# A change to a kernel

A Trainium2 kernel in raw Bass. Each change is traced through the code before it is run; then its result is given, and at the end why.

## The inputs

From the reference program:

~~~python
kernel_name = 'mk_adaln_ffn_d1_seqx_r2_9d275b'
~~~

The reference program's inputs, by name, type and shape:

~~~text
x: float32 [16, 512, 512]
fside_16xSxS_0: float32 [16, 512, 512]
cond_64: float32 [16, 64]
mask_BxS_bk0: bool [16, 512]
L0_cond_g_in: float32 [512]
L0_cond_null_attn_bias: float32 [16]
L0_cond_Wq: float32 [512, 1024]
L0_cond_Wkv: float32 [512, 128]
L0_cond_Wo: float32 [1024, 512]
L0_cond_g_out: float32 [512]
L0_ffn_norm_weight: float32 [512]
L0_ffn_router_weight: float32 [16, 512]
L0_ffn_router_bias: float32 [16]
L0_ffn_fc1_weight: float32 [16, 2048, 512]
L0_ffn_fc1_bias: float32 [16, 2048]
L0_ffn_fc2_weight: float32 [16, 512, 2048]
L0_ffn_fc2_bias: float32 [16, 512]
~~~

## The kernel

This version passes the check below. Parts that the changes do not touch are left out, as marked.

~~~python
from contextlib import ExitStack
import concourse.bass as bass
import concourse.mybir as mybir
from concourse.alu_op_type import AluOpType as ALU
F32 = mybir.dt.float32
F32R = mybir.dt.float32r
BF16 = mybir.dt.bfloat16
I32 = mybir.dt.int32
U32 = mybir.dt.uint32
U8 = mybir.dt.uint8
I16 = mybir.dt.int16
U16 = mybir.dt.uint16
ACT = mybir.ActivationFunctionType
AX_X = mybir.AxisListType.X
P = 128
B, S, D = 16, 512, 512
H, DH = 16, 64
E, F = 16, 2048
N = B * S
NT = N // P
QT = S // P
KD = D // P
KO = H * DH // P
CAP = N // E
CT = CAP // P
# ... lines 26 to 30 left out
MASKED = -1e30
NONE = NT
# ... lines 33 to 35 left out
EP = E + 2
# ... lines 37 to 53 left out
    def __init__(self, eng, sem, base=0):
        self.eng, self.sem, self.base, self.n = eng, sem, base, 0
    def inc(self, instruction):
        instruction.then_inc(self.sem, 1)
        self.n += 1
    def wait(self):
        self.eng.wait_ge(self.sem, self.base + self.n)
# ... lines 61 to 67 left out
def alone(eng, passed):
    eng.sem_inc(passed, 1)
def make_lists(nc, ctx, io, keep):
    with ExitStack() as scope:
        def sb(name, shape, dt=F32):
            return scope.enter_context(nc.sbuf_tensor("lists_" + name, shape, dt))
        def sem(name):
            return ctx.enter_context(nc.semaphore("lists_" + name))
# ... lines 76 to 182 left out
                step.inc(nc.vector.tensor_scalar(keep["unseen"][:, :], seen[:, :], -1.0, 1.0, ALU.mult, ALU.add))
# ... lines 184 to 223 left out
def attend(nc, ctx, io, keep):
    with ExitStack() as scope:
        def sb(name, shape, dt=F32):
            return scope.enter_context(nc.sbuf_tensor("attend_" + name, shape, dt))
        signals = keep["signals"]
        cleared = [s for name in list(ATTEND_SIGNALS)[:CLEARED] for s in signals[name]]
        def sem(name):
            return signals[name][0]
# ... lines 232 to 268 left out
        bank = [scope.enter_context(nc.psum_tensor(f"attend_bank{n}", [P, 512], F32)) for n in range(8)]
# ... lines 270 to 308 left out
        null_in, begun, passed = sem("null_in"), sem("begun"), sem("passed")
        CONSTANTS = 9
        ident, half = keep["ident"], keep["half"]
# ... lines 312 to 330 left out
        with nc.Block() as block:
# ... lines 332 to 843 left out
            def _(pe):
# ... lines 845 to 881 left out
                def products(n, b):
# ... lines 883 to 885 left out
                    for t in range(2):
                        place = slice(DH - t * DH, 3 * DH - t * DH)
                        heads = slice(8 * b + t, 8 * b + 8, 2)
                        last = matmul3(nc, b_pv[b][:, :], (v_hi[:, place], v_lo[:, place]),
# ... lines 890 to 895 left out
                def project(n):
# ... lines 897 to 900 left out
                    for k in range(KO):
                        last = matmul3(nc, b_o[:, :], (oT_hi[:, k, :], oT_lo[:, k, :]),
# ... lines 903 to 906 left out
                def logits(n):
                    done(pe, xnT_copied, n)
                    for k in range(KD):
                        last = nc.tensor.matmul(b_lg[:, 0:E], xnT[:, k, :], keep["router_wT"][:, k, :],
# ... lines 911 to 1068 left out
def route_and_experts(nc, ctx, io, keep):
    HALF = CAP // 2
# ... lines 1071 to 1075 left out
    J = NT // (P // E)
    L = P // E
    W = J * P
    HW = W // 2
    ROUNDS = 16
    HALVES = ROUNDS // 2
    CUT = 384
# ... lines 1083 to 1089 stand in the diff
            return scope.enter_context(nc.sbuf_tensor("experts_" + name, shape, dt))
        def sem(name):
            return ctx.enter_context(nc.semaphore("experts_" + name))
# ... lines 1093 to 1112 left out
        b2 = sb("b2_sb", [P, D])
        pos_a = sb("pos_a", [P, EP, NT], BF16)
        pos_b = sb("pos_b", [P, EP, NT], BF16)
# ... lines 1116 to 1128 stand in the diff
        chosen_sum = sb("chosen_sum", [P, CT])
        none_chosen = sb("none_chosen", [P, CT])
        next_weight = sb("next_weight", [P, CT])
        weight = sb("weight", [P, CT])
        warm = sb("warm", [P, 1])
        rows = sb("rows", [P, CT, D])
        y = sb("y_out", [P, CT, D])
        b_a, b_b, b_c = bank("b_a"), bank("b_b"), bank("b_c")
        b_y = [bank(f"b_y{c}") for c in range(CT)]
        b_turn = bank("b_turn")
# ... lines 1139 to 1160 left out
        base = sb("base", [P, 1])
        found = [sb("found_hi", [P, 1]), sb("found_lo", [P, 1])]
        share = sb("share", [P, 1])
        same_r, same_h, ident_r = [h_lo[:, 0, 0, n * P:(n + 1) * P] for n in range(3)]
        same_i, same, before = p1_copy[:, 0:P].bitcast(I32), p1_copy[:, P:2 * P], p5_copy[:, 0:P]
        tile_id = sb("tile_id", [P, NT])
# ... lines 1167 to 1172 stand in the diff
        val_turned, val_ready, key_ready, low_ready = sem("val_turned"), sem("val_ready"), sem("key_ready"), sem("low_ready")
        iota_ready, same_int, same_ready, before_ready = (
            sem("iota_ready"), sem("same_int"), sem("same_ready"), sem("before_ready"))
        counted_d, counted_a, summed = sem("counted_d"), sem("counted_a"), sem("summed")
        limit_ready, next_limit_ready, met_ready = sem("limit_ready"), sem("next_limit_ready"), sem("met_ready")
        shifted, exp_ready = sem("shifted"), sem("exp_ready")
        gt_ranked, eq_ranked, gt_summed, eq_summed = (
            sem("gt_ranked"), sem("eq_ranked"), sem("gt_summed"), sem("eq_summed"))
# ... lines 1181 to 1187 stand in the diff
        lg_by_row = lg.rearrange("p (j l e) -> p j l e", l=L, e=E)
        high = key.bitcast(I16).rearrange("p (w two) -> p w two", two=2)[:, :, 1]
# ... lines 1190 to 1199 left out
        s_done, w1_hi_done, w1_lo_done = sem("s_done"), sem("w1_hi_done"), sem("w1_lo_done")
# ... lines 1201 to 1205 left out
        hot_step, hot_ready, list_summed, name_ready, list_ready, list_moved = (
            sem("hot_step"), sem("hot_ready"), sem("list_summed"), sem("name_ready"), sem("list_ready"),
            sem("list_moved"))
        meta_in, rows_in, rows_id_ready, next_ready = sem("meta_in"), sem("rows_in"), sem("rows_id_ready"), sem("next_ready")
        ids_ready, weight_ready = sem("ids_ready"), sem("weight_ready")
        x_turned, x_raw_ready, t_ready = sem("x_turned"), sem("x_raw_ready"), sem("t_ready")
        x_hi_ready, x_lo_ready = sem("x_hi_ready"), sem("x_lo_ready")
        passed, x_copied = sem("passed"), sem("x_copied")
        def side_of(tensor, side, blocks):
            return tensor[:, bass.ds(side, 1), blocks, :, :].rearrange("p o b k t -> p (o b k t)")
        with nc.Block() as block:
            @block.sync
            def _(sp):
                def load_w1(chunk, slot):
                    sp.dma_start(w1_raw[:, slot, :, :].rearrange("p b n -> p (b n)"),
                                 io["w1"][bass.ds(chunk, 1), :, :].rearrange("o p n -> p (o n)"))\
                        .then_inc(w1_in[slot], 16)
                def load_w2(chunk, slot):
                    sp.dma_start(w2_raw[:, slot, :], io["w2"][bass.ds(chunk, 1), :, :].rearrange("o p n -> p (o n)"))\
                        .then_inc(w2_in[slot], 16)
                def load_b2(e):
                    sp.wait_ge(y_based, CT + e * CT)
                    sp.dma_start(b2[:, :], io["b2"][bass.ds(e, 1), :].to_broadcast([P, D])).then_inc(b2_in, 16)
                load_w1(0, 0)
                sp.dma_start(b1[:, :, :], io["b1"]).then_inc(b1_in, 16)
                load_w1(1, 1)
                load_w2(0, 0)
                load_w2(1, 1)
                sp.dma_start(io["out"].rearrange("(a n) d -> a (n d)", a=16),
# ... lines 1235 to 1247 stand in the diff
                    for q in range(1, Q + 1):
                        if q == 4:
                            load_b2(e)
                        sp.wait_ge(w1_lo_done, 2 * (e * Q + q + 2))
                        load_w1(e * Q + (q + 3), (q + 1) % 2)
                        sp.wait_ge(w2_lo_done, e * Q + q + 1)
                        load_w2(e * Q + (q + 2), q % 2)
                last = E - 1
                for q in range(1, Q):
# ... lines 1257 to 1259 left out
                    if g + 3 < G:
                        sp.wait_ge(w1_lo_done, 2 * (g + 2))
# ... lines 1262 to 1266 left out
            def _(pool):
                def weight_sums(turn, g, slot):
                    pool.wait_ge(w1_in[slot], (turn + 1) * 16)
                    if not (isinstance(g, int) and g < 2):
                        pool.wait_ge(w1_lo_done, (g - 1) * 2)
                    alone(pool, passed)
# ... lines 1273 to 1276 left out
                    pool.wait_ge(s_done, g * 4 + 1)
                    nc.gpsimd.tensor_tensor(s2, s1, a11, ALU.subtract).then_inc(s_done, 1)
# ... lines 1279 to 1306 stand in the diff
                            .then_inc(first_rows[c] if first else rows_in, 16)
                def keep_ids(n):
                    nc.gpsimd.tensor_copy(next_ids[:, :], ahead[:, TOKEN, :]).then_inc(next_ready, 1)
                def adopt(n):
                    pool.wait_ge(next_ready, 2 * (n + 1))
                    alone(pool, passed)
                    nc.gpsimd.tensor_copy(ids[:, :], next_ids[:, :]).then_inc(ids_ready, 1)
                    nc.gpsimd.tensor_copy(weight[:, :], next_weight[:, :]).then_inc(weight_ready, 1)
                    pool.wait_ge(weight_ready, n + 1)
                    pool.wait_ge(ids_ready, n + 1)
                    alone(pool, passed)
                def add_rows(n):
                    for c in range(CT):
                        pool.wait_ge(y_scaled, n * CT + c + 1)
                        alone(pool, passed)
                        pool.indirect_dma_start(io["out"], bass.IndirectOffsetOnAxis(ids[:, c:c + 1], 0), y[:, c, :],
                                                None, compute_op=ALU.add).then_inc(y_added, 16)
                pool.iota(same_i, [[1, P]], base=P, channel_multiplier=-1).then_inc(same_int, 1)
                pool.memset(zero, 0.0).then_inc(iota_ready, 1)
# ... lines 1326 to 1333 stand in the diff
                          allow_small_or_imprecise_dtypes=True).then_inc(iota_ready, 1)
                pool.iota(ids_b[:, :], [[2, LB]], base=1 - LB, channel_multiplier=0,
                          allow_small_or_imprecise_dtypes=True).then_inc(iota_ready, 1)
                pool.memset(pos_a[:, E:EP, :], -1.0).then_inc(iota_ready, 1)
                pool.memset(pos_b[:, E:EP, :], 0.0).then_inc(iota_ready, 1)
# ... lines 1339 to 1354 stand in the diff
                fetch_meta(0)
                keep_ids(0)
# ... lines 1357 to 1366 stand in the diff
                        if q == 7:
                            move_list(e + 2)
                        elif q == 8:
                            fetch_meta(e + 2)
                    add_rows(e)
# ... lines 1372 to 1377 stand in the diff
                pool.wait_ge(y_added, E * CT * 16)
                pool.wait_ge(meta_in, (E + 1) * CT * 16)
            @block.scalar
            def _(act):
                def split_w1_raw(turn, slot):
                    act.wait_ge(w1_in[slot], (turn + 1) * 16)
                    nc.scalar.activation(w1_hi[:, slot, 0:3, :], w1_raw[:, slot, 1:4, :], ACT.Copy).then_inc(w1_hi_done, 1)
                def split_w1_sums(g, slot):
                    act.wait_ge(s_done, (g + 1) * 4)
                    nc.scalar.activation(w1_hi[:, slot, 3:7, :], s_raw[:, slot, :, :], ACT.Copy)\
                        .then_inc(w1_hi_done, 1)
                def x_copy(n, k, source):
                    first = RAW_B12 if k < 2 else RAW_B22
                    act.wait_ge(x_turned, n * KD + k + 1)
# ... lines 1392 to 1394 left out
                def split_x_raw(n, side):
                    act.wait_ge(x_raw_ready, n * KD)
# ... lines 1397 to 1456 left out
                for a in range(2):
                    act.wait_ge(val_turned, a + 1)
                    nc.scalar.activation(val[:, a * HW:(a + 1) * HW], b_val[a][:, :], ACT.Copy).then_inc(val_ready, 1)
                act.wait_ge(key_ready, 2)
                for n in range(ROUNDS):
                    act.wait_ge(limit_ready, n + 1)
                    for k, cols, out in ((1, slice(0, W), slice(0, W)), (3, slice(CUT, W), slice(W, 2 * W - CUT))):
                        nc.scalar.activation(reached_a[:, out], searched(n)[:, cols], ACT.Sign, bias=limits(n)[:, k:k + 1],
                                             scale=-1.0, accum_out=count_a[:, k:k + 1]).then_inc(counted_a, 1)
                    if n == 1:
                        nc.scalar.activation(low, low_bits, ACT.Copy, scale=UNIT).then_inc(low_ready, 1)
# ... lines 1468 to 1470 left out
                    elif n == 8:
                        split_w1_raw(0, 0)
                    elif n == 9:
                        split_w1_sums(0, 0)
                    elif n == 10:
                        split_w1_raw(0, 1)
                    elif n == 11:
                        split_w1_sums(1, 1)
# ... lines 1479 to 1485 stand in the diff
                adopt_b1(0)
                act.wait_ge(x_turned, 1)
                first_raw(RAW_B11, b_b11[:, :])
                first_split(B11, b_b11[:, :])
                act.wait_ge(x_turned, 2)
                first_split(B21, b_b21[:, :])
                act.wait_ge(x_turned, 3)
                first_raw(RAW_B12, b_b12[:, :])
                act.wait_ge(x_turned, 4)
# ... lines 1495 to 1499 left out
                with act.Fori(0, E - 1) as e:
                    side = act.snap((e + 1) % 2)
                    for q in range(1, Q):
                        middle, end = (), ()
                        if q == 4:
                            middle = (lambda: x_copy(e + 1, 0, b_c),)
                            end = (lambda: x_copy(e + 1, 1, b_turn),)
                        elif q == 5:
                            middle = (lambda: x_copy(e + 1, 2, b_c),)
                            end = (lambda: x_copy(e + 1, 3, b_turn),)
                        elif q == 6:
                            middle = (lambda: split_x_raw(e + 1, side),)
                            end = (lambda: split_x_sums(e + 1, side),)
                        elif q == Q - 1:
                            end = (lambda: adopt_b1(e + 1),)
                        period(e, q, e * Q + q, e * (Q // 2) + q // 2, middle=middle, end=end)
                    period(e + 1, 0, e * Q + Q, e * (Q // 2) + Q // 2,
                           end=tuple(lambda c=c: scale_row(e, c) for c in range(CT)))
# ... lines 1518 to 1523 left out
            def _(dve):
                def split_w1(g, slot, part):
                    dve.wait_ge(w1_hi_done, g * 2 + part + 1)
                    of, source = ((slice(0, 3), w1_raw[:, slot, 1:4, :]), (slice(3, 7), s_raw[:, slot, :, :]))[part]
                    nc.vector.tensor_tensor(w1_lo[:, slot, of, :], source, f32(w1_hi[:, slot, of, :]), ALU.subtract)\
                        .then_inc(w1_lo_done, 1)
                def digit(of, n, tiles, times):
                    return of[:, bass.ds(n, 1), tiles].rearrange("p o t -> p t o")\
                        .to_broadcast([P, tiles.stop - tiles.start, times])
# ... lines 1533 to 1539 stand in the diff
                        nc.vector.tensor_tensor(hot_a[:, :, :], digit(pos_a, n, slice(0, NT), LA),
# ... lines 1541 to 1554 stand in the diff
                    nc.vector.tensor_tensor(hot_b[:, half, :], digit(pos_b, 0, half, LB),
                                            ids_b[:, :].unsqueeze(1).to_broadcast([P, NT // 2, LB]),
                                            ALU.is_equal).then_inc(first_hot, 1)
                    nc.vector.tensor_tensor(hot_a[:, half, :], digit(pos_a, 0, half, LA),
                                            ids_a[:, :].unsqueeze(1).to_broadcast([P, NT // 2, LA]),
                                            ALU.is_equal).then_inc(hot_ready, 1)
                    dve.wait_ge(first_hot, a + 1)
                    nc.vector.tensor_tensor(named[:, half, 0, :], hot_b[:, half, :],
                                            tile_ids[:, half].unsqueeze(2).to_broadcast([P, NT // 2, LB]),
                                            ALU.mult).then_inc(hot_ready, 1)
                def weigh(n):
                    dve.wait_ge(meta_in, (n + 1) * CT * 16)
                    nc.vector.tensor_reduce(chosen_sum[:, :], rows_meta[:, :, :], AX_X, ALU.add).then_inc(weight_step, 1)
                    dve.wait_ge(weight_step, n * 4 + 1)
                    nc.vector.tensor_scalar(none_chosen[:, :], chosen_sum[:, :], 0.0, None, ALU.is_equal).then_inc(weight_step, 1)
                    dve.wait_ge(weight_step, n * 4 + 2)
                    nc.vector.tensor_tensor(chosen_sum[:, :], chosen_sum[:, :], none_chosen[:, :], ALU.add).then_inc(weight_step, 1)
                    dve.wait_ge(weight_step, n * 4 + 3)
                    nc.vector.reciprocal(chosen_sum[:, :], chosen_sum[:, :]).then_inc(weight_step, 1)
                    dve.wait_ge(weight_step, n * 4 + 4)
                    if not (isinstance(n, int) and n == 0):
# ... lines 1576 to 1592 stand in the diff
                                            x_raw[:, RAW_B11:, :, :].rearrange("p b k t -> p (b k t)"),
                                            f32(side_of(x_hi, side, slice(B11, T1))), ALU.subtract).then_inc(x_lo_ready, 1)
                def split_x_sums(n, side):
                    dve.wait_ge(x_hi_ready, (n - 1) * 2 + 2)
                    nc.vector.tensor_tensor(side_of(x_lo, side, slice(T1, T4 + 1)),
                                            y[:, :, :].rearrange("p b n -> p (b n)"),
                                            f32(side_of(x_hi, side, slice(T1, T4 + 1))), ALU.subtract).then_inc(x_lo_ready, 1)
                def x_sum(out, k, left, right):
                    nc.vector.tensor_tensor(y[:, out - T1, k * HALF:(k + 1) * HALF], left, right, ALU.subtract)\
# ... lines 1602 to 1604 left out
                def first_sum(out, left, right):
                    nc.vector.tensor_tensor(y[:, out - T1, :], left, right, ALU.subtract).then_inc(t_ready, 2)
                def first_low(out, source, ready):
                    dve.wait_ge(first_hi, ready)
                    nc.vector.tensor_tensor(side_of(x_lo, 0, slice(out, out + 1)), source,
                                            f32(side_of(x_hi, 0, slice(out, out + 1))), ALU.subtract).then_inc(first_lo, 1)
                def x_first(n, k, source):
                    dve.wait_ge(x_raw_ready, (n - 1) * KD + k + 1)
                    x_sum(T1, k, source[:, 0:HALF], x_raw[:, RAW_B11, k, :])
                def x_others(n, k, source):
                    dve.wait_ge(x_raw_ready, (n - 1) * KD + k + 3)
# ... lines 1616 to 1661 left out
                soft = Count(dve, r_soft)
# ... lines 1663 to 1666 left out
                def shift(a):
                    soft.wait()
# ... lines 1669 to 1671 left out
                def total(a):
                    dve.wait_ge(exp_ready, 1)
                    t = tiles(a, 2)
                    soft.inc(nc.vector.tensor_reduce(row_sum[:, t], gate[:, t, :], AX_X, ALU.add))
                def invert():
                    soft.wait()
                    soft.inc(nc.vector.reciprocal(row_sum[:, :], row_sum[:, :]))
                def normalise(a):
                    soft.wait()
                    t = tiles(a, 4)
# ... lines 1682 to 1698 stand in the diff
                          13: (normalise, 2), 14: (normalise, 3), 15: (shares,)}
                def search(r):
# ... lines 1701 to 1703 left out
                    for k, cols, out in ((2, slice(0, W), slice(0, W)), (3, slice(0, CUT), slice(W, W + CUT))):
                        nc.vector.tensor_scalar(reached_d[:, out], data[:, cols], now[:, k:k + 1], None, ALU.is_ge, ALU.add,
                                                accum_out=count_d[:, k:k + 1]).then_inc(counted_d, 1)
                    if last_hi or last_lo:
                        nc.vector.tensor_scalar(base[:, :], now[:, 0:1], step_of(r) / 2, None, ALU.add).then_inc(next_limit_ready, 1)
                    else:
                        nc.vector.tensor_scalar(next_limit[:, :], ladder[:, :], step_of(r + 1), now[:, 0:1],
                                                ALU.mult, ALU.add).then_inc(next_limit_ready, 1)
# ... lines 1712 to 1770 left out
                nc.vector.scalar_tensor_tensor(flag_g, rank_g, b_gt[:, 0:1], greater, ALU.add, ALU.mult).then_inc(flag_ready, 1)
                dve.wait_ge(eq_summed, 1)
                for a in range(2):
                    cols = slice(a * HW, (a + 1) * HW)
                    nc.vector.scalar_tensor_tensor(flag_e[:, cols], rank_e[:, cols], b_eq[:, 0:1], equal[:, cols],
                                                   ALU.add, ALU.mult).then_inc(flag_ready, 1)
# ... lines 1777 to 1783 left out
                def chosen(a):
                    held = gate[:, tiles(a, 2), :].rearrange("p t e -> p (t e)")
                    nc.vector.scalar_tensor_tensor(held, b_pos[a][:, :], 0.0, held, ALU.is_lt, ALU.mult).then_inc(meta_ready, 1)
                first, others = slice(0, 1), slice(1, E)
                for a in range(2):
                    dve.wait_ge(pos_turned, a + 1)
                    step.inc(places(first, a))
                step.wait()
                soft.wait()
                digits(first)
# ... lines 1794 to 1800 stand in the diff
                    chosen(a)
                split_w1(0, 0, 1)
                step.wait()
                digits(others)
                for part in range(2):
                    split_w1(1, 1, part)
                hot(1, 0)
# ... lines 1808 to 1825 left out
                dve.sem_inc(y_based, CT)
                period(0, 0, ahead=False, end=(lambda: hot(1, 2),))
                def of_expert(e, side):
                    first = isinstance(e, int)
                    for q in range(1, Q):
                        middle, end = (), ()
                        if first and q == 1:
# ... lines 1833 to 1843 stand in the diff
                            end = (lambda: x_first(e + 1, 1, b_turn),)
                            if first:
                                end += (lambda: hot(e + 2, 2), lambda: hot(e + 2, 3))
                        elif q == 5:
                            middle = (lambda: x_others(e + 1, 0, b_c),)
                            end = (lambda: x_others(e + 1, 1, b_turn),)
                        elif q == 6:
                            middle = (lambda: name(e + 2),)
                            end = (lambda: split_x_raw(e + 1, side),)
                        elif q == 7:
                            middle = (lambda: split_x_sums(e + 1, side),)
                            if first:
                                end = (lambda: weigh(1),)
                        period(q, e * Q + q, middle=middle, end=end)
                    period(0, e * Q + Q, middle=(lambda: base_row(e, 0),),
                           end=tuple(lambda c=c: base_row(e, c) for c in range(1, CT)))
# ... lines 1860 to 1862 left out
                for q in range(1, Q):
                    period(q, (E - 1) * Q + q, ahead=q < Q - 1)
                for c in range(CT):
                    base_row(E - 1, c)
            @block.tensor
            def _(pe):
                def make_list(n):
                    first = isinstance(n, int) and n == 0
                    if not first:
                        pe.wait_ge(hot_ready, 4 + n)
                    for t in range(NT):
# ... lines 1874 to 1882 stand in the diff
                def turn(n, k, target):
                    if k == 0:
                        pe.wait_ge(rows_in, n * CT * 16)
                    for i, c in enumerate((2, 3, 0, 1)):
                        last = nc.tensor.transpose(target[:, i * P:(i + 1) * P], rows[:, c, k * P:(k + 1) * P],
                                                   keep["ident"][:, :])
                    last.then_inc(x_turned, 1)
                def product(target, slot, w, side, x, first, last_in):
                    for k in range(2):
                        cols = slice(k * P, (k + 1) * P)
# ... lines 1893 to 1895 left out
                        for i, (left, right) in enumerate(((left_hi, right_hi), (left_hi, right_lo), (left_lo, right_hi))):
                            last = nc.tensor.matmul(target[:, 0:HALF], left, right, start=first and k == 0 and i == 0,
                                                    stop=last_in and k == 1 and i == 2, skip_group_check=True)
                    last.then_inc(product_done, 1)
                def fc2(e, q, f, c):
                    slot = q % 2
                    if f == 0 and q == 0:
                        pe.wait_ge(y_based, e * CT + c + 1)
                    cols = slice(c * P, (c + 1) * P)
                    last = matmul3(nc, b_y[c][:, :], (h_hi[:, slot, f, cols], h_lo[:, slot, f, cols]),
# ... lines 1906 to 1917 left out
                def period(e, q, g, side, rows=None, after_c0=None, after_p4=None, turned=None):
# ... lines 1919 to 1948 left out
                    product(b_a, slot, A22, side, T4, False, True)
# ... lines 1950 to 1954 left out
                        fc2(*rows, 1, 3)
                def turn_next(n, k, g):
# ... lines 1957 to 1963 stand in the diff
                def list_after(n):
                    pe.wait_ge(t_ready, n * 8)
                    make_list(n)
                for j in range(J):
                    if j % 4 == 0:
                        pe.wait_ge(lg_ready, j // 4 + 1)
                    last = nc.tensor.transpose(b_val[j // 4][:, (j % 4) * P:(j % 4 + 1) * P],
                                               lg[:, j * P:(j + 1) * P], keep["ident"][:, :])
                    if j % 4 == 3:
                        last.then_inc(val_turned, 1)
                pe.wait_ge(same_ready, 3)
                for n in range(ROUNDS):
                    pe.wait_ge(counted_a, 2 * (n + 1))
                    nc.tensor.matmul(b_met[:, 0:4], same_h, count_a[:, :], start=True, stop=False)
# ... lines 1978 to 1984 stand in the diff
                nc.tensor.matmul(b_gt[:, 0:1], before, rank_g[:, W - 1:W], start=False, stop=True).then_inc(gt_summed, 1)
                nc.tensor.matmul(b_eq[:, 0:1], same, rank_g[:, W - 1:W], start=False, stop=False)
# ... lines 1987 to 1989 left out
                for j in range(J):
                    nc.tensor.matmul(b_pos[j // 4][:, (j % 4) * P:(j % 4 + 1) * P], flag_g[:, j * P:(j + 1) * P],
                                     ident_r, start=j % 4 == 0, stop=False, skip_group_check=True)
                for j in range(J):
                    if j % 4 == 0:
                        pe.wait_ge(flag_ready, j // 4 + 2)
                    last = nc.tensor.matmul(b_pos[j // 4][:, (j % 4) * P:(j % 4 + 1) * P], flag_e[:, j * P:(j + 1) * P],
                                            ident_r, start=False, stop=j % 4 == 3, skip_group_check=True)
                    if j % 4 == 3:
# ... lines 1999 to 2008 stand in the diff
                        last = nc.tensor.transpose(target[:, at:at + P], rows[:, c, k * P:(k + 1) * P], keep["ident"][:, :])
                        if c % 2 == 1 and k % 2 == 1:
                            last.then_inc(x_turned, 1)
                pe.wait_ge(w1_lo_done, 1)
                pe.wait_ge(first_lo, 1)
                product(b_a, 0, A11, 0, B11, True, False)
                pe.wait_ge(first_lo, 2)
                product(b_c, 0, A12, 0, B21, True, True)
                pe.wait_ge(w1_lo_done, 2)
# ... lines 2018 to 2031 left out
                def of_expert(e, side, next_side):
                    first = isinstance(e, int)
                    for q in range(1, Q):
                        after_c0, after_p4, turned = None, None, None
                        if first and q == 2:
                            after_c0 = lambda: make_list(1)
                        elif q in (4, 5):
                            after_c0 = lambda: turn_next(e + 1, (q - 4) * 2, e * Q + q)
                            if q == 5:
                                turned = lambda: pe.wait_ge(t_ready, (e + 1) * 8 + 1)
                            after_p4 = lambda: turn_next(e + 1, (q - 4) * 2 + 1, e * Q + q)
                        elif q == 6:
                            after_c0 = lambda: list_after(e + 2)
                            turned = lambda: pe.wait_ge(t_ready, (e + 1) * 8 + 5)
                        period(e, q, e * Q + q, side, (e, q - 1), after_c0, after_p4, turned)
                    period(e + 1, 0, e * Q + Q, next_side, (e, Q - 1))
# ... lines 2048 to 2056 left out
def program(nc, io):
    ctx = ExitStack()
    with ctx:
        def sb(name, shape, dt=F32):
            return ctx.enter_context(nc.sbuf_tensor(name, shape, dt))
        keep = {
            "ident": sb("ident", [P, P]),
            "logits": sb("logits", [P, NT + 1, E]),
            "unseen": sb("unseen_tiles", [P, NT]),
            "xn_filled": ctx.enter_context(nc.semaphore("xn_filled")),
            "xn_dram": nc.dram_tensor("xn_dram", [(NT + 1) * P, D], F32).ap(),
            "meta_dram": nc.dram_tensor("meta_dram", [N, E], F32).ap(),
            "weight_dram": nc.dram_tensor("weight_dram", [4 * KO, P], F32).ap(),
            "kl_dram": nc.dram_tensor("kl_dram", [NPAIR, KCOLS], I32).ap(),
# ... lines 2071 to 2134 left out
~~~

## The check

Each version is built for the chip and then run in the instruction-level simulator with its race detector on. The run must end, and the outputs must be finite and agree with the reference within bounds. A version can fail by a data race, a semaphore race, a deadlock, NaN or inf, wrong values, a read of memory that it has not written, or a refusal by the build. The simulator fills memory that was never written with NaN and refuses most reads of bytes that still belong to an earlier tile. The race detector takes semaphore waits and drains, with what follows from them, as order. Queue order serves between TensorE's matmuls and transposes, except in the row-tile case below; on another engine it does not order a compute instruction's write after an earlier compute instruction's read, whatever the distance. It also counts as data races, when nothing orders them, two engines on one PSUM bank and 32-partition quadrant, reads included; two matmuls from different row tiles of one tiling mode into one bank and quadrant; and two Pool instructions in which different Q7 cores both read or both write the same 16 partitions, the cores being counted from each operand's start partition. A wait on an engine's compute instruction covers its earlier compute instructions. Most reads of SBUF or PSUM bytes last written under another tensor's name are refused, padding included.

## Change 1, to the kernel above

~~~diff
--- before.py
+++ after.py
@@ -1083,7 +1083,7 @@
     UNIT = 2.0 ** -16
     LA, LB = 32, CAP // 32
     WHOLE = 1.5 * 2 ** 23
-    SOURCE, WEIGHT, TOKEN = range(3)
+    SOURCE, TOKEN = range(2)
     with ExitStack() as scope:
         scope.enter_context(nc.allow_low_precision(reason="counts are whole numbers up to 1024"))
         def sb(name, shape, dt=F32):
@@ -1116,13 +1116,17 @@
         ids_a = sb("ids_a", [P, LA], BF16)
         ids_b = sb("ids_b", [P, LB], BF16)
         tile_ids = sb("tile_ids", [P, NT], BF16)
-        from_ids = sb("from_ids", [P, NT], BF16)
         part_id = sb("part_id", [P, 1])
         hot_a = sb("hot_a", [P, NT, LA], BF16)
-        named = sb("named", [P, NT, 3, LB], BF16)
-        list_i = sb("list_i", [LA, LB // CT, 3, CT], I32)
+        named = sb("named", [P, NT, 2, LB], BF16)
+        list_i = sb("list_i", [LA, LB // CT, 2, CT], I32)
         name_f = sb("name_f", [LA, LB])
-        ahead = sb("ahead", [P, 3, CT], U32)
+        ahead = sb("ahead", [P, 2, CT], U32)
+        spread_to = sb("spread_to", [LA, LB // CT, P], BF16)
+        first_x = sb("first_x", [LA, 2, LB], BF16)
+        first_part_f = sb("first_part_f", [P, CT])
+        first_all = sb("first_all", [P, CT], I32)
+        name_all = sb("name_all", [LA, LB // CT, CT], I32)
         next_ids = sb("next_ids", [P, CT], U32)
         ids = sb("ids", [P, CT], U32)
         rows_meta = sb("rows_meta", [P, CT, E])
@@ -1167,6 +1171,7 @@
         source = sb("source", [P, NT])
         b_val, b_pos = b_y[0:2], b_y[2:4]
         b_met, b_gt, b_eq = b_a, b_b, b_c
+        b_spread = b_a
         b_b11, b_b21, b_b12, b_b22 = b_y[0], b_y[1], b_b, b_turn
         hot_b = zero.bitcast(BF16)[:, 0:NT * LB].rearrange("p (t b) -> p t b", b=LB)
         lg_ready = sem("lg_ready")
@@ -1181,7 +1186,9 @@
         flag_ready, pos_turned, meta_ready, meta_out = (
             sem("flag_ready"), sem("pos_turned"), sem("meta_ready"), sem("meta_out"))
         r_step, r_soft = sem("r_step"), sem("r_soft")
-        first_hot, first_from, first_part = sem("first_hot"), sem("first_from"), sem("first_part")
+        first_hot, first_part = sem("first_hot"), sem("first_part")
+        spread_ready, first_read, first_spread, first_taken, first_ids_ready = (
+            sem("spread_ready"), sem("first_read"), sem("first_spread"), sem("first_taken"), sem("first_ids_ready"))
         first_raw_ready, first_hi, first_lo, weight_step = sem("first_raw_ready"), sem("first_hi"), sem("first_lo"), sem("weight_step")
         first_rows = [sem(f"first_rows{c}") for c in range(CT)]
         by_row = keep["logits"][:, 0:NT, :].rearrange("p (l j) e -> p j l e", j=J)
@@ -1235,13 +1242,13 @@
                              io["x"].rearrange("(a n) d -> a (n d)", a=16)).then_inc(x_copied, 16)
                 sp.wait_ge(w1_lo_done, 2)
                 load_w1(2, 0)
+                sp.wait_ge(w1_lo_done, 4)
+                load_w1(3, 1)
                 sp.wait_ge(meta_ready, 2)
                 sp.wait_ge(x_turned, KD)
                 for n in range(L):
-                    sp.dma_start(keep["meta_dram"].rearrange("(p t) c -> p t c", t=NT)[:, n * J:(n + 1) * J, :],
+                    sp.dma_start(keep["meta_dram"].rearrange("(l j p) c -> p l j c", l=L, p=P)[:, n, :, :],
                                  gate[:, :, :].rearrange("p (j l) c -> p l j c", l=L)[:, n, :, :]).then_inc(meta_out, 16)
-                sp.wait_ge(w1_lo_done, 4)
-                load_w1(3, 1)
                 sp.wait_ge(w2_lo_done, 1)
                 load_w2(2, 0)
                 with sp.Fori(0, E - 1) as e:
@@ -1279,28 +1286,33 @@
                     pool.wait_ge(s_done, g * 4 + 3)
                     nc.gpsimd.tensor_tensor(s4, a12, s2, ALU.subtract).then_inc(s_done, 1)
                 def move_list(n):
-                    pool.wait_ge(list_ready, 3 * (n + 1))
+                    pool.wait_ge(meta_in, n * CT * 16)
+                    alone(pool, passed)
+                    pool.wait_ge(list_ready, 2 * n)
                     alone(pool, passed)
                     pool.dma_start(ahead[:, :, :].rearrange("p f c -> p (f c)"),
                                    list_i[:, :, :, :].rearrange("a q f c -> a (q f c)").bitcast(U32)).then_inc(list_moved, 16)
                 def fetch_meta(n):
-                    pool.wait_ge(list_moved, (n + 1) * 16)
-                    alone(pool, passed)
                     if isinstance(n, int) and n == 0:
                         pool.wait_ge(meta_out, 16 * L)
+                        pool.wait_ge(first_ids_ready, 2)
                     else:
+                        pool.wait_ge(list_moved, n * 16)
+                        alone(pool, passed)
                         pool.wait_ge(next_ready, 2 * n)
-                        alone(pool, passed)
+                    alone(pool, passed)
                     for c in range(CT):
                         pool.indirect_dma_start(rows_meta[:, c, :], None, keep["meta_dram"],
-                                                bass.IndirectOffsetOnAxis(ahead[:, WEIGHT, c:c + 1], 0)).then_inc(meta_in, 16)
+                                                bass.IndirectOffsetOnAxis(ahead[:, TOKEN, c:c + 1], 0)).then_inc(meta_in, 16)
                 def fetch_rows(n):
-                    pool.wait_ge(list_moved, (n + 1) * 16)
+                    first = isinstance(n, int) and n == 0
+                    if first:
+                        pool.wait_ge(first_ids_ready, 1)
+                    else:
+                        pool.wait_ge(list_moved, n * 16)
+                        alone(pool, passed)
+                        pool.wait_ge(x_turned, n * KD)
                     alone(pool, passed)
-                    first = isinstance(n, int) and n == 0
-                    if not first:
-                        pool.wait_ge(x_turned, n * KD)
-                        alone(pool, passed)
                     for c in range(CT):
                         pool.indirect_dma_start(rows[:, c, :], None, keep["xn_dram"],
                                                 bass.IndirectOffsetOnAxis(ahead[:, SOURCE, c:c + 1], 0))\
@@ -1326,8 +1338,6 @@
                 pool.memset(share[:, :], -(CAP + 1.0) / L).then_inc(iota_ready, 1)
                 pool.iota(tile_id[:, :], [[1, J], [J, L]], base=0, channel_multiplier=0,
                           allow_small_or_imprecise_dtypes=True).then_inc(iota_ready, 1)
-                pool.iota(tile_ids[:, :], [[1, J], [J, L]], base=0, channel_multiplier=0,
-                          allow_small_or_imprecise_dtypes=True).then_inc(iota_ready, 1)
                 pool.iota(part_id[:, :], [[1, 1]], base=0, channel_multiplier=1,
                           allow_small_or_imprecise_dtypes=True).then_inc(iota_ready, 1)
                 pool.iota(ids_a[:, :], [[1, LA]], base=0, channel_multiplier=0,
@@ -1339,16 +1349,12 @@
                 pool.wait_ge(same_ready, 1)
                 pool.affine_select(out=before, in_=same, compare_op=ALU.is_gt, fill=0.0, base=0,
                                    pattern=[[1, P]], channel_multiplier=-1).then_inc(before_ready, 1)
+                pool.memset(spread_to[:, :, :], 1.0).then_inc(spread_ready, 1)
+                pool.wait_ge(spread_ready, 1)
+                pool.affine_select(out=spread_to[:, :, :], in_=spread_to[:, :, :], compare_op=ALU.is_equal, fill=0.0, base=0,
+                                   pattern=[[-1, LB // CT], [1, P]], channel_multiplier=-(LB // CT)).then_inc(spread_ready, 1)
                 weight_sums(0, 0, 0)
                 weight_sums(0, 1, 1)
-                for a in range(2):
-                    half = slice(a * NT // 2, (a + 1) * NT // 2)
-                    pool.wait_ge(first_hot, a + 1)
-                    alone(pool, passed)
-                    nc.gpsimd.tensor_tensor(named[:, half, 1, :], hot_b[:, half, :],
-                                            from_ids[:, half].unsqueeze(2).to_broadcast([P, NT // 2, LB]),
-                                            ALU.mult).then_inc(first_from, 1)
-                move_list(0)
                 fetch_rows(0)
                 weight_sums(1, 2, 0)
                 weight_sums(1, 3, 1)
@@ -1357,10 +1363,12 @@
                 pool.wait_ge(x_copied, 16)
                 weight_sums(2, 4, 0)
                 move_list(1)
-                fetch_meta(1)
-                adopt(0)
-                with pool.Fori(0, E - 1) as e:
+                def of_expert(e):
+                    first = isinstance(e, int)
                     fetch_rows(e + 1)
+                    if first:
+                        fetch_meta(1)
+                        adopt(0)
                     keep_ids(e + 1)
                     for q in range(3, Q + 2):
                         weight_sums(e * (Q // 2) + (q + 2) // 2, e * Q + (q + 2), q % 2)
@@ -1372,6 +1380,9 @@
                     weight_sums(e * (Q // 2) + (Q + 4) // 2, e * Q + (Q + 4), 0)
                     pool.wait_ge(y_added, (e + 1) * CT * 16)
                     adopt(e + 1)
+                of_expert(0)
+                with pool.Fori(1, E - 1) as e:
+                    of_expert(e)
                 for q in range(3, Q - 2):
                     weight_sums((E - 1) * (Q // 2) + (q + 2) // 2, (E - 1) * Q + q + 2, q % 2)
                 add_rows(E - 1)
@@ -1479,7 +1490,7 @@
                 for a in range(2):
                     half = slice(a * NT // 2, (a + 1) * NT // 2)
                     act.wait_ge(first_hot, a + 1)
-                    nc.scalar.activation(named[:, half, 2, :], hot_b[:, half, :], ACT.Copy, scale=part_id[:, 0:1])\
+                    nc.scalar.activation(named[:, half, 1, :], hot_b[:, half, :], ACT.Copy, scale=part_id[:, 0:1])\
                         .then_inc(first_part, 1)
                 act.wait_ge(b1_in, 16)
                 nc.scalar.activation(warm[:, :], b1[:, 0, 0:1], ACT.Gelu).then_inc(passed, 1)
@@ -1533,7 +1544,7 @@
                 def hot(n, part):
                     if part == 0:
                         dve.wait_ge(list_summed, n)
-                        nc.vector.tensor_tensor(named[:, :, 2, :], digit(pos_b, n, slice(0, NT), LB),
+                        nc.vector.tensor_tensor(named[:, :, 1, :], digit(pos_b, n, slice(0, NT), LB),
                                                 ids_b[:, :].unsqueeze(1).to_broadcast([P, NT, LB]),
                                                 ALU.is_equal).then_inc(hot_step, 1)
                     elif part == 1:
@@ -1541,14 +1552,13 @@
                                                 ids_a[:, :].unsqueeze(1).to_broadcast([P, NT, LA]),
                                                 ALU.is_equal).then_inc(hot_step, 1)
                     elif part == 2:
-                        dve.wait_ge(hot_step, (n - 1) * 4 + 1)
-                        for f, numbers in ((0, tile_ids), (1, from_ids)):
-                            nc.vector.tensor_tensor(named[:, :, f, :], named[:, :, 2, :],
-                                                    numbers[:, :].unsqueeze(2).to_broadcast([P, NT, LB]),
-                                                    ALU.mult).then_inc(hot_step, 1)
+                        dve.wait_ge(hot_step, (n - 1) * 3 + 1)
+                        nc.vector.tensor_tensor(named[:, :, 0, :], named[:, :, 1, :],
+                                                tile_ids[:, :].unsqueeze(2).to_broadcast([P, NT, LB]),
+                                                ALU.mult).then_inc(hot_step, 1)
                     else:
-                        dve.wait_ge(hot_step, (n - 1) * 4 + 4)
-                        nc.vector.tensor_scalar(named[:, :, 2, :], named[:, :, 2, :], part_id[:, :], None,
+                        dve.wait_ge(hot_step, (n - 1) * 3 + 3)
+                        nc.vector.tensor_scalar(named[:, :, 1, :], named[:, :, 1, :], part_id[:, :], None,
                                                 ALU.mult).then_inc(hot_ready, 1)
                 def first_list(a):
                     half = slice(a * NT // 2, (a + 1) * NT // 2)
@@ -1576,17 +1586,30 @@
                         dve.wait_ge(weight_ready, n)
                     nc.vector.tensor_tensor(next_weight[:, :], rows_meta[:, :, bass.ds(n, 1)].rearrange("p c o -> p (c o)"),
                                             chosen_sum[:, :], ALU.mult).then_inc(next_ready, 1)
+                def name_first():
+                    dve.wait_ge(list_summed, 1)
+                    nc.vector.tensor_copy(first_x[:, :, :].rearrange("a f b -> a (f b)"), b_turn[0:LA, 0:2 * LB]).then_inc(first_read, 1)
+                    dve.wait_ge(first_spread, 1)
+                    nc.vector.tensor_copy(first_part_f[:, :], b_spread[:, CT:2 * CT]).then_inc(first_taken, 1)
+                    dve.wait_ge(first_taken, 1)
+                    nc.vector.scalar_tensor_tensor(ahead[:, SOURCE, :].bitcast(I32), b_spread[:, 0:CT], float(N), first_part_f[:, :],
+                                                   ALU.min, ALU.add).then_inc(first_ids_ready, 1)
+                    nc.vector.scalar_tensor_tensor(first_all[:, :], b_spread[:, 0:CT], 0.0, first_part_f[:, :],
+                                                   ALU.add, ALU.add).then_inc(first_taken, 1)
+                    dve.wait_ge(first_taken, 2)
+                    nc.vector.tensor_scalar(ahead[:, TOKEN, :].bitcast(I32), first_all[:, :], N - 1, None, ALU.bitwise_and)                        .then_inc(first_ids_ready, 1)
                 def name(n):
                     dve.wait_ge(list_summed, n + 1)
-                    nc.vector.tensor_copy(name_f[:, :], b_turn[0:LA, 2 * LB:3 * LB]).then_inc(name_ready, 1)
-                    dve.wait_ge(name_ready, n + 1)
-                    if not (isinstance(n, int) and n == 0):
-                        dve.wait_ge(list_moved, n * 16)
-                    tile, origin = [b_turn[0:LA, f * LB:(f + 1) * LB].rearrange("a (q c) -> a q c", c=CT) for f in range(2)]
+                    nc.vector.tensor_copy(name_f[:, :], b_turn[0:LA, LB:2 * LB]).then_inc(name_ready, 1)
+                    dve.wait_ge(name_ready, 2 * n - 1)
+                    if not (isinstance(n, int) and n == 1):
+                        dve.wait_ge(list_moved, (n - 1) * 16)
+                    tile = b_turn[0:LA, 0:LB].rearrange("a (q c) -> a q c", c=CT)
                     part = name_f[:, :].rearrange("a (q c) -> a q c", c=CT)
-                    for f, left, by, right in ((SOURCE, origin, P, part), (WEIGHT, part, NT, tile), (TOKEN, tile, P, part)):
-                        nc.vector.scalar_tensor_tensor(list_i[:, :, f, :], left, float(by), right, ALU.mult, ALU.add)\
-                            .then_inc(list_ready, 1)
+                    nc.vector.scalar_tensor_tensor(name_all[:, :, :], tile, 0.0, part, ALU.add, ALU.add).then_inc(name_ready, 1)
+                    nc.vector.scalar_tensor_tensor(list_i[:, :, SOURCE, :], tile, float(N), part, ALU.min, ALU.add)                        .then_inc(list_ready, 1)
+                    dve.wait_ge(name_ready, 2 * n)
+                    nc.vector.tensor_scalar(list_i[:, :, TOKEN, :], name_all[:, :, :], N - 1, None, ALU.bitwise_and)                        .then_inc(list_ready, 1)
                 def split_x_raw(n, side):
                     dve.wait_ge(x_hi_ready, (n - 1) * 2 + 1)
                     nc.vector.tensor_tensor(side_of(x_lo, side, slice(B11, T1)),
@@ -1682,17 +1705,15 @@
                     soft.inc(nc.vector.tensor_tensor(gate[:, t, :], gate[:, t, :], spread(row_sum[:, t], [P, NT // 4, E]),
                                                      ALU.mult))
                 def sources():
-                    dve.wait_ge(iota_ready, 9)
-                    soft.inc(nc.vector.tensor_scalar(source[:, :], tile_id[:, :], -1.0, float(NONE), ALU.mult, ALU.add))
-                    soft.wait()
-                    soft.inc(nc.vector.tensor_tensor(source[:, :].rearrange("p (j l) -> p j l", l=L),
-                                                     source[:, :].rearrange("p (j l) -> p j l", l=L),
-                                                     keep["unseen"][:, :].rearrange("p (l j) -> p j l", j=J), ALU.mult))
+                    dve.wait_ge(iota_ready, 8)
+                    soft.inc(nc.vector.scalar_tensor_tensor(source[:, :].rearrange("p (j l) -> p j l", l=L),
+                                                            keep["unseen"][:, :].rearrange("p (l j) -> p j l", j=J), float(NONE),
+                                                            tile_id[:, :].rearrange("p (j l) -> p j l", l=L), ALU.mult, ALU.add))
                 def from_where():
                     soft.wait()
-                    soft.inc(nc.vector.tensor_tensor(from_ids[:, :], source[:, :], tile_id[:, :], ALU.add))
+                    soft.inc(nc.vector.tensor_scalar(tile_ids[:, :], source[:, :], float(P), None, ALU.mult))
                 def shares():
-                    dve.wait_ge(iota_ready, 9)
+                    dve.wait_ge(iota_ready, 8)
                     soft.inc(nc.vector.tensor_scalar(ids_b[:, :], ids_b[:, :], 1.0 / (2 * LB), None, ALU.mult))
                 beside = {0: (highest, 0), 1: (highest, 1), 2: (shift, 0), 3: (shift, 1), 4: (shift, 2), 5: (shift, 3), 6: (sources,), 7: (from_where,),
                           8: (total, 0), 9: (total, 1), 10: (invert,), 11: (normalise, 0), 12: (normalise, 1),
@@ -1794,7 +1815,7 @@
                 for a in range(2):
                     first_list(a)
                 split_w1(0, 0, 0)
-                name(0)
+                name_first()
                 for a in range(2):
                     step.inc(places(others, a))
                 for a in range(2):
@@ -1833,11 +1854,15 @@
                             middle = (lambda: hot(1, 1),)
                             end = (lambda: hot(1, 3),)
                         elif first and q == 2:
-                            middle = (lambda: weigh(0), lambda: name(1))
-                        elif q == (3 if first else 2):
+                            middle = (lambda: name(1), lambda: weigh(0))
+                        elif first and q == 3:
                             end = (lambda: hot(e + 2, 0), lambda: hot(e + 2, 1))
-                        elif not first and q == 3:
+                        elif q == 1:
+                            end = (lambda: hot(e + 2, 0),)
+                        elif q == 2:
                             middle = (lambda: weigh(e + 1),)
+                            end = (lambda: hot(e + 2, 1),)
+                        elif q == 3:
                             end = (lambda: hot(e + 2, 2), lambda: hot(e + 2, 3))
                         elif q == 4:
                             middle = (lambda: x_first(e + 1, 0, b_c),)
@@ -1874,9 +1899,8 @@
                         if first and t % (NT // 2) == 0:
                             half = t // (NT // 2) + 1
                             pe.wait_ge(hot_ready, 2 * half)
-                            pe.wait_ge(first_from, half)
                             pe.wait_ge(first_part, half)
-                        last = nc.tensor.matmul(b_turn[0:LA, 0:3 * LB], hot_a[:, t, :],
+                        last = nc.tensor.matmul(b_turn[0:LA, 0:2 * LB], hot_a[:, t, :],
                                                 named[:, t, :, :].rearrange("p f b -> p (f b)"),
                                                 start=(t == 0), stop=(t == NT - 1))
                     last.then_inc(list_summed, 1)
@@ -1957,7 +1981,7 @@
                     if k % 2 == 0:
                         pe.wait_ge(sum_done, g * 3 + 1)
                     elif k == 1:
-                        pe.wait_ge(list_ready, 3 * (n + 1))
+                        pe.wait_ge(list_ready, 2 * n)
                     else:
                         pe.wait_ge(t_ready, n * 8 + 2)
                     turn(n, k, b_c if k % 2 == 0 else b_turn)
@@ -1978,7 +2002,7 @@
                     pe.wait_ge(counted_d, 2 * (n + 1))
                     nc.tensor.matmul(b_met[:, 0:4], same_r, count_d[:, :], start=False, stop=True).then_inc(summed, 1)
                 pe.wait_ge(before_ready, 1)
-                pe.wait_ge(iota_ready, 9)
+                pe.wait_ge(iota_ready, 8)
                 nc.tensor.matmul(b_gt[:, 0:1], same, share[:, :], start=True, stop=False)
                 nc.tensor.matmul(b_eq[:, 0:1], same, share[:, :], start=True, stop=False)
                 pe.wait_ge(gt_ranked, 1)
@@ -1999,10 +2023,14 @@
                         last.then_inc(pos_turned, 1)
                 pe.sem_inc(fc2_done, 1)
                 make_list(0)
+                pe.wait_ge(spread_ready, 2)
+                pe.wait_ge(first_read, 1)
+                for n in range(LB // CT):
+                    last = nc.tensor.matmul(b_spread[:, 0:2 * CT], spread_to[:, n, :], first_x[:, :, n * CT:(n + 1) * CT],
+                                            start=n == 0, stop=n == LB // CT - 1)
+                last.then_inc(first_spread, 1)
                 for c in range(CT):
                     pe.wait_ge(first_rows[c], 16)
-                    if c == 2:
-                        pe.wait_ge(list_ready, 3)
                     for k in range(KD):
                         target = ((b_b11, b_b21), (b_b12, b_b22))[c // 2][k // 2]
                         at = (k % 2) * HALF + (c % 2) * P
~~~

### Trace

1. Hunks in order.
- Fields shrink to SOURCE=0, TOKEN=1.
- `from_ids` goes; `named`, `list_i`, `ahead` hold 2 fields; new `spread_to`, `first_x`, `first_part_f`, `first_all`, `name_all`.
- `b_spread = b_a`.
- `first_from` goes; five new semaphores.
- SP: `load_w1(3, 1)` moves before the meta stores; `meta_dram` is laid out `(l j p)`.
- Pool: `move_list` waits `meta_in` and `list_ready` 2n; fetches wait `first_ids_ready` or `list_moved` 16n.
- The `tile_ids` iota goes.
- `spread_to` is built; the Pool `named` products and `move_list(0)` go.
- Pool expert 0 is peeled, with `fetch_meta(1)` and `adopt(0)` inside.
- ACT writes `named` field 1.
- `hot` makes 3 `hot_step` increments.
- `name_first` is new; `name` is rewritten.
- `sources`, `from_where`, `iota_ready` 8.
- DVE schedule of `hot`, `weigh`, `name`.
- PE: narrower list matmul, `list_ready` 2n, spread matmuls, the `list_ready` 3 wait removed.

2. Sizes and values. N=8192, NT=64, CAP=512, CT=4, LA=32, LB=16, J=8, L=8. `source` = unseen·64 + tile, times 128, at most 127·128; 127 fits bf16's 8 significant bits. `first_x` gets such values and partition ids up to 127, both exact. SOURCE = min(128·t', 8192) + part, at most 8319, inside the 65·128 = 8320 rows of `xn_dram`. TOKEN = (128·t' + part) & 8191 = 128·tile + part. The meta row (l·8 + j)·128 + p equals 128·tile + p, since `tile_id` at (j,l) is j + 8l. The indices agree.

3. Spread. The select keeps p − q − 4a = 0 for `spread_to[a, q, p]`. Output partition p = 4a+q receives `first_x[a, f, 4q+c]` in column 4f+c. The old DMA put `list_i[a, q]` (16 words per a over 4 partitions) on partition 4a+q: the same mapping. Operands are bf16, K=32 from partition 0, output [128, 8] fp32 with start on n=0. The memset and select are separated by `spread_ready` 1, and PE waits 2.

4. Bank `b_a`. Earlier it is `b_gt`'s neighbour `b_met`, read in the search rounds; PE's `flag_ready` waits on later DVE work cover those DVE reads. The spread is a 32-row matmul after full-row ones; PE waits `first_read` 1, which follows DVE's `list_summed` 1 wait, so earlier matmuls have completed. Next writer: `product(b_a, 0, A11, ...)` after `first_rows[c]` 16. Those DMAs follow `first_ids_ready` 1 only. Question: is the `first_all` instruction, which reads `b_spread[:, 0:CT]` after the SOURCE write, ordered before that product? PE also waits `first_lo` 1, from DVE's `first_low`, which needs ACT's work on turned rows and so comes after `name_first` on DVE. A wait on a DVE instruction covers earlier ones, which closes it.

5. Removed `list_ready` 3 wait at c == 2. It guarded `b_turn` (= `b_b22`) against DVE reads. The only read now is the `first_x` copy, and PE waits `first_read` 1 before any transpose.

6. Operand legality. Each `scalar_tensor_tensor` has at most one PSUM tensor input, as the Trainium skill page "PSUM — Partial Sum Buffer" requires. The bitwise_and runs int32 to int32 with an integer immediate, exact in raw-bit mode per the Trainium skill page on DVE scalar operands and raw-bit mode. Same-engine reads: `first_taken` 1 and 2, `name_ready` 2n−1 and 2n. `name(0)` is gone, so `name(1)` takes `name_ready` to 1, 2; `name(16)` to 31, 32. `name_all` rewrite at n+1 follows the `list_moved` 16n wait, which follows `list_ready` 2n; `name_f` rewrite follows `list_summed` n+2, behind `turn_next`'s `list_ready` wait.

7. Counts. `iota_ready`: `zero`, `share`, `tile_id`, `part_id`, `ids_a`, `ids_b`, `pos_a`, `pos_b` = 8, matching. `list_moved`: `move_list(n)` brings 16n, n=1..16. `list_ready` is 2n after `name(n)`. `hot_step`: n=1 gives part 0 →1, part 1 →2, part 2 →3; part 3 waits 3.

8. New `hot` order for n=1: `hot(1,0)`, `hot(1,2)` (waits 1, gives 2), `hot(1,1)` (3), `hot(1,3)` waits 3. For later n: 0, 1, 2, 3. `hot(e+2,0)` at q=1 waits `list_summed` e+2, given by `list_after(e+1)` in the previous expert's q=6. No cycle.

9. `ahead` write against Pool readers. `move_list(1)` overwrites `ahead`. Readers of list 0: `fetch_rows(0)` DMAs, `fetch_meta(0)` DMAs, `keep_ids(0)`.
- `fetch_meta(0)`: `meta_in` 64 wait closes it.
- `fetch_rows(0)`: `list_ready` 2 follows `list_summed` 2 on PE, after the `first_rows` waits.
- `keep_ids(0)`: a Pool `tensor_copy` reading `ahead[:, TOKEN, :]`, incrementing `next_ready`. Between it and `move_list(1)` stand `pool.wait_ge(x_copied, 16)` and `weight_sums(2, 4, 0)`. The latter has `pool.wait_ge(s_done, g * 4 + 1)` and `g * 4 + 3`, waits on Pool instructions issued after `keep_ids(0)`; these cover it. In the loop, `weight_sums` calls likewise stand between `keep_ids(e+1)` and `move_list(e+2)`.

10. Is `keep_ids(0)`'s read ordered after DVE's TOKEN write? `fetch_meta(0)` waits `first_ids_ready` 2 before it. For `keep_ids(1)`: `fetch_rows(1)` waits `list_moved` 16, and `adopt(0)` waits `ids_ready` 1 before `next_ids` is rewritten. `move_list(1)` against DVE's own writes of `ahead` follows from the same wait.

11. `next_ready` order. `keep_ids(0)` →1, `weigh(0)` →2; `fetch_meta(1)` waits 2, `adopt(0)` waits 2. `keep_ids(1)` comes after that wait; `weigh(1)` needs `meta_in` 128, from `fetch_meta(1)`. `adopt(1)` waits 4. `move_list(2)` waits `meta_in` 128; `move_list(16)` waits 1024; the end waits 17·64 with fetches 0..16. `meta_in` 64 is waited before the next four DMAs issue.

12. Deadlock around the reorder. `fetch_rows(1)` now precedes `fetch_meta(1)` and waits `x_turned` 4, long met. Pool before the loop: `move_list(1)` needs `name(1)` at DVE q=2, needing PE `make_list(1)` at q=2, needing weights up to about chunk 3 or 4; `weight_sums(2,4,0)` precedes `move_list(1)` as before. `fetch_meta(1)` waits `weigh(0)`, right after `name(1)`. Then `weight_sums` g=5. This dependence on q=2's middle existed before with the two calls swapped; `name(1)` waits only on PE.

13. SP. `w1_lo_done` 4 now precedes the meta stores. It needs `split_w1(1,1,·)` on DVE, before `hot(1,0)`, fed by ACT in rounds 10 and 11; none waits for `meta_out`. Pool's `weight_sums(1,3,1)` needs `load_w1(3,1)`, now earlier.

14. `tile_ids` is written by `from_where` under `soft.inc`; `soft.wait()` before `digits(first)` orders its first read. `hot_step` for `weigh(e+1)` moving to q=2: it needs `meta_in` from `fetch_meta(e+1)` and `adopt(e)`, which follows `y_added` of expert e−1. Pool reaches `adopt(e)` after `weight_sums` g=(e−1)Q+Q+4, needing `w1_lo_done` 2(eQ+3), chunks through eQ+2. The period bodies are left out; before the loop `split_w1` has done chunks 0 and 1, and period g splits g+1, so chunk eQ+2 is done by period eQ+1, before q=2.

15. Weighing. Counts, indices and orderings close. The riskiest new access is the `first_all` read of `b_spread`, closed by `pe.wait_ge(first_lo, 1)`; residual risk lies in the earlier `weigh` and builder checks. The forecast is a pass.

Verdict before the run: it passes the check (chance of passing: 66 in 100).

### Result

The version passed the check. It also gave the right result on a Trainium2 chip.

## Why change 1 passed

A near version failed with a data race:

~~~text
RaceCondition: Single-core race (core 0)
WRITE(experts_ahead) without proper synchronization with prior op READ(experts_ahead) that updates experts_meta_in to 16, but this WRITE only waited on experts_meta_in >= 0 since its last clear or decrement (18 increments before that are not counted). The current op is SDMA packets on SWDGE queue 0 (qPoolDynamic) engines 0,1,2,3,4,5,6,7,8,9,10,11,12,13,14,15 (#8 on engine 0).
[cut]
~~~

From that version to this one:

~~~diff
--- before.py
+++ after.py
@@ -1287,4 +1287,6 @@
                     nc.gpsimd.tensor_tensor(s4, a12, s2, ALU.subtract).then_inc(s_done, 1)
                 def move_list(n):
+                    pool.wait_ge(meta_in, n * CT * 16)
+                    alone(pool, passed)
                     pool.wait_ge(list_ready, 2 * n)
                     alone(pool, passed)
~~~

The weak place is `ahead`. `move_list(1)` overwrites it by DMA, while the four gathers of `fetch_meta(0)` read `ahead[:, TOKEN, c:c + 1]` as offsets.

Before the change, DVE ran `weigh(0)` and then `name(1)`. `weigh(0)` opens with `dve.wait_ge(meta_in, (n + 1) * CT * 16)`, which is 64, so the `list_ready` wait in `move_list(1)` implied that the gathers had finished. The change swaps the order to `name(1)`, `weigh(0)`, and `list_ready` 2 no longer implies that.

The new line `pool.wait_ge(meta_in, n * CT * 16)` restores the order: for n=1 it waits for 1·4·16 = 64, all four gathers.

The near version lacks this wait. Its message shows a Pool-queue DMA writing `experts_ahead` after a read that brings `experts_meta_in` to 16, having waited only for `>= 0`. That is likely `move_list(1)` against the c=0 gather of `fetch_meta(0)`.

The rule comes from the check and the message: a semaphore wait or a drain, with what follows from it, orders the write after the read. A shared queue orders a later write after an earlier read only within one ring, that is one queue of one DMA engine. The Trainium skill page "DMA: Bandwidth & Descriptors" agrees that nothing orders DMAs across the 16 DMA engines without a wait on the completion semaphore. No chip run of the near version is shown.

The trace in hindsight. The forecast was right. Step 9 decided it: "`meta_in` 64 wait closes it". Step 12 saw the swap but tested it only for deadlock, missing that it made this wait necessary. Step 15 ranked `b_spread` riskiest; the near run points at `ahead`.

False steps:
- Step 3, "16 words per a": the old `list_i` held 4·3·4 = 48 words per a, 12 per partition.
- Step 12, "`name(1)` waits only on PE": it also waits on DVE's `name_ready` 1 and 2.
- Step 7, "part 1 →2, part 2 →3" for n=1: DVE runs `hot(1, 2)` before `hot(1, 1)`, so part 2 gives 2 and part 1 gives 3, as step 8 says; the wait for 3 in part 3 holds either way.
- Step 8, "New `hot` order for n=1": the lines that place those four calls are unchanged; only the `hot_step` counts are new.
- Step 14, "`hot_step` for `weigh(e+1)`": `weigh` neither waits on nor increments `hot_step`; its own steps count in `weight_step`.

Step 4 rested on the left-out call site of `first_low`; steps 12 and 14 guessed at left-out `period` bodies. The pass settles the earlier `weigh` and the builder checks.

To carry over. When two calls on one engine swap order, list the waits in the call that now runs second and check which other engine relied on them through the first call's semaphore. An index buffer read by indirect DMAs needs a wait on their full completion count, direct or implied by another wait, or an explicit Pool drain, before it is overwritten.
